# A change to a kernel

A Trainium2 kernel in Tile for eight cores. Each change is traced through the code before it is run; then its result is given, and at the end why.

## The inputs

From the reference program:

~~~python
kernel_name = 'mk_adj_preln_d2_adj_512_a450c2'
def setup_float32(seed: int = 0):
    np.random.seed(seed)
    _w = jnp.asarray
    def _rec_inputs():
        import jax
        import jax.numpy as jnp
        _gk = jax.random.key(0)
        x = -0.0002928 + 1 * jax.random.normal(jax.random.fold_in(_gk, 1), (128, 128, 512), jnp.float32)
        _a = jax.random.bernoulli(jax.random.fold_in(_gk, 2), 0.03125, (128, 128, 128))
        _a = jnp.logical_or(_a, jnp.swapaxes(_a, -1, -2))
        _a = jnp.logical_or(_a, jnp.eye(128, dtype=bool))
        _af = _a.astype(jnp.float32)
        _af = _af * jax.random.uniform(jax.random.fold_in(_gk, 3), (128, 128, 128), jnp.float32, 0.05, 1)
        adj = _af
        _nm = jnp.ones((128, 128), dtype=bool)
        nodemask = jnp.where(_nm, 1.0, 0.0).astype(jnp.float32)
        return x, adj, nodemask
    x, adj, nodemask = _rec_inputs()
    def _L0_gnn_setup():
        import jax, jax.numpy as jnp
        import numpy as np
        B, N, DIN, DOUT, K = (4, 2048, 512, 512, 3)
        key = jax.random.key(0)
        ks = jax.random.split(key, 8)
        X = jax.random.normal(ks[0], (B, N, DIN), dtype=jnp.float32)
        A = jax.random.uniform(ks[1], (B, N, N), dtype=jnp.float32)
        Wv = jax.random.normal(ks[2], (DIN, DOUT), dtype=jnp.float32) * 0.02
        bv = jax.random.normal(ks[3], (DOUT,), dtype=jnp.float32) * 0.02
        aw = jax.random.normal(ks[4], (2 * DOUT, 1), dtype=jnp.float32) * 0.05
        ab = jax.random.normal(ks[5], (1,), dtype=jnp.float32) * 0.05
        Wk = jax.random.normal(ks[6], (K, DIN, DOUT), dtype=jnp.float32) * 0.02
        bk = jax.random.normal(ks[7], (K, DOUT), dtype=jnp.float32) * 0.02
        return {'X': X, 'A': A, 'Wv': Wv, 'bv': bv, 'aw': aw, 'ab': ab, 'Wk': Wk, 'bk': bk}
    _L0_gnn_all = _L0_gnn_setup()
    _L0_gnn_in = {k: v for k, v in _L0_gnn_all.items() if k in ('Wv', 'bv', 'aw', 'ab', 'Wk', 'bk', )}
    del _L0_gnn_all
    def _L1_gnn_setup():
        import jax, jax.numpy as jnp
        import numpy as np
        B, N, IN_DIM, ATT_DIM = (2, 8192, 512, 512)
        key = jax.random.key(0)
        k1, k2, k3, k4 = jax.random.split(key, 4)
        X = jax.random.normal(k1, (B, N, IN_DIM), dtype=jnp.float32)
        adj = jax.random.uniform(k2, (B, N, N), dtype=jnp.float32)
        mask = jnp.ones((B, N), dtype=jnp.float32)
        Wqk = jax.random.normal(k3, (IN_DIM, 2 * ATT_DIM), dtype=jnp.float32) / np.sqrt(IN_DIM)
        Wv = jax.random.normal(k4, (IN_DIM, IN_DIM), dtype=jnp.float32) / np.sqrt(IN_DIM)
        return {'X': X, 'adj': adj, 'mask': mask, 'Wqk': Wqk, 'Wv': Wv}
    _L1_gnn_all = _L1_gnn_setup()
    _L1_gnn_in = {k: v for k, v in _L1_gnn_all.items() if k in ('Wqk', 'Wv', )}
    del _L1_gnn_all
    return {
        "x": x,
        "adj": adj,
        "nodemask": nodemask,
        "L0_gnn_Wv": _L0_gnn_in["Wv"],
        "L0_gnn_bv": _L0_gnn_in["bv"],
        "L0_gnn_aw": _L0_gnn_in["aw"],
        "L0_gnn_ab": _L0_gnn_in["ab"],
        "L0_gnn_Wk": _L0_gnn_in["Wk"],
        "L0_gnn_bk": _L0_gnn_in["bk"],
        "L1_gnn_Wqk": _L1_gnn_in["Wqk"],
        "L1_gnn_Wv": _L1_gnn_in["Wv"],
    }
def setup_inputs():
    return {k: jnp.asarray(v).astype(jnp.bfloat16) for k, v in setup_float32(0).items()}
~~~

## The kernel

This version passes the check below. Lines that stand in the diff are not repeated here, as marked.

~~~python
from contextlib import ExitStack
from concourse import bass, mybir
from concourse.libnrt import ArmIdentity, PhysicalAddress, get_dma_mask_from_physical
from concourse.masks import make_identity
BF = mybir.dt.bfloat16
F32 = mybir.dt.float32
ALU = mybir.AluOpType
ACT = mybir.ActivationFunctionType
AX = mybir.AxisListType
ET = mybir.EngineType
NB = 16
D = 512
# ... lines 13 to 22 stand in the diff
        "x": (c, None, None),
        "adj": (c, None, None),
        "nodemask": (c, None),
    }
def _phys_by_logical():
    phys = {}
    for k in range(512):
        a = ArmIdentity(k, n=512)
        phys[(a.node_id_4, a.logical)] = a.pa.phys
    return phys
class St:
    pass
def kernel(tc, ins, outs):
    nc = tc.nc
    x_d, adj_d, mask_d = ins["x"], ins["adj"], ins["nodemask"]
    out_d = outs[0]
    NG = len(GROUPS)
    with ExitStack() as es:
        def pool(name, bufs, **kw):
            return es.enter_context(tc.tile_pool(name=name, bufs=bufs, **kw))
        const = pool("const", 1)
        work = pool("work", 2)
        accp = pool("acc", 4, space=bass.MemoryType.PSUM)
        trp = pool("trp", 2, space=bass.MemoryType.PSUM)
        smp = pool("smp", 2, space=bass.MemoryType.PSUM)
# ... lines 48 to 117 stand in the diff
                for c in range(KC):
                    nc.tensor.matmul(pu[:, 2 * k:2 * k + 2], lhsT=wvT[:, c, k * 128:(k + 1) * 128], rhs=awr[:, c, :],
                                     start=(c == 0), stop=(c == KC - 1))
            nc.vector.tensor_copy(u[:].rearrange("p k t -> p (k t)"), pu[:, 0:8])
            pc = smp.tile([128, D], F32, name="sm")
            for t in range(2):
                for c in range(KC):
                    nc.tensor.matmul(pc[:, 0:1], lhsT=bvb[:, c, :], rhs=awbv[:, t * 4 + c:t * 4 + c + 1],
                                     start=(t == 0 and c == 0), stop=(t == 1 and c == KC - 1))
# ... lines 127 to 145 stand in the diff
            st = work.tile([128, 6], F32, name=name + "st", bufs=4)
            nc.vector.bn_stats(st[:], xin)
            nc.vector.bn_aggr(q.mv[:, b, :], st[:])
        def ln_rstd(q, name):
            n = q.n
            q.rstd = work.tile([128, GN], F32, name=name + "rs")
            nc.vector.tensor_scalar(q.rstd[:, 0:n], q.mv[:, 0:n, 1], LN_EPS, None, ALU.add)
            nc.gpsimd.tensor_tensor(q.rstd[:, 0:n], q.rstd[:, 0:n], mhalf[:, 0:n], ALU.pow)
        def ln_norm(q, xin, name):
            hs = []
            for b in range(q.n):
                h = work.tile([128, D], BF, name=name + "h", bufs=4)
                nc.vector.tensor_scalar(h[:], xin[b], q.mv[:, b, 0:1], q.rstd[:, b:b + 1], ALU.subtract, ALU.mult)
# ... lines 159 to 185 stand in the diff
                xb = work.tile([128, D], F32, name="xb", bufs=4)
                nc.gpsimd.tensor_tensor(xb[:], q.x[b], bsum[:], ALU.add)
                q.xb.append(xb)
        def l0_s(g):
            q = G[g]
            n = q.n
# ... lines 192 to 227 stand in the diff
            nc.scalar.copy(q.TT[:, 0:q.n, :], ptt[:, 0:q.n, :])
        def l0_Y(g, b):
# ... lines 230 to 236 stand in the diff
        def l0_Z(g, b):
# ... lines 238 to 244 stand in the diff
            q.z.append(z)
        def l0_H(g, b):
# ... lines 247 to 258 stand in the diff
                ln_rstd(q, "b")
        def l1_norm(g):
# ... lines 261 to 290 stand in the diff
            pw = smp.tile([128, D], F32, name="sm")
            nc.tensor.transpose(pw[0:n, 0:128], q.w[:, 0:n], identf[:])
            wr = work.tile([GN, 128], F32, name="wr")
            nc.vector.scalar_tensor_tensor(wr[0:n, :], pw[0:n, 0:128], INV_SCALE, maskr[0:n, g, :], ALU.mult, ALU.mult)
            mx = work.tile([GN, 4], F32, name="mx")
# ... lines 296 to 304 stand in the diff
            pp = smp.tile([128, D], F32, name="sm")
# ... lines 306 to 318 stand in the diff
            lo, hi = G[g].s, G[g].s + G[g].n
            for wv, (s0, n) in enumerate(WAVES):
                if lo < s0 + n <= hi:
                    send(wv)
        phys_of = _phys_by_logical()
        out_v = out_d[:, :, :].rearrange("(r b) i d -> i r b d", r=8)
        out_f = out_d[:, :, :].rearrange("(r b) i d -> r (b i d)", r=8)
        def send(wv):
            s0, n = WAVES[wv]
            sem = cc.sems[wv]
            sv = xt[:, s0:s0 + n, :]
# ... lines 330 to 337 stand in the diff
                    nc.sync.dma_start(out=out_v[:, 0, s0:s0 + n, :], in_=sv)
                    cc.wait_inc(sem, inc, acquire=[recv[wv][:]])
                    if wv < DRAM_WAVES:
                        nc.sync.dma_start(out=out_f[1:8, s0 * 128 * D:(s0 + n) * 128 * D],
                                          in_=recv[wv][:].rearrange("r b i d -> r (b i d)"))
                    else:
                        for b in range(n):
                            nc.sync.dma_start(out=out_v[:, 1:8, s0 + b, :], in_=recv[wv][:, :, b, :])
                else:
                    tgt = phys_of[(arm.node_id_4, arm.logical - rank)]
                    pa = PhysicalAddress.from_phys(tgt, node_id=arm.node_id_4)
                    dst = (recv[wv][rank - 1, :, :, :].rearrange("b i d -> i b d") if wv < DRAM_WAVES
                           else recv[wv][:, rank - 1, :, :])
                    cc.remote_dma(dst, sv, remote_sem=sem, pid=pa.pnc, routing_id=pa.rid,
                                  dma_engine_mask=get_dma_mask_from_physical(arm.pa.phys, tgt))
        def prep_pool():
            nc.gpsimd.tensor_tensor(bsum[:], bk[:, 0, :], bk[:, 1, :], ALU.add)
            nc.gpsimd.tensor_tensor(bsum[:], bsum[:], bk[:, 2, :], ALU.add)
        def prep_adjm(g):
# ... lines 357 to 438 stand in the diff
~~~

## The check

Each version is built for the chip and then run in the instruction-level simulator with its race detector on. The run must end, and the outputs must be finite and agree with the reference within bounds. A version can fail by a data race, a semaphore race, a deadlock, NaN or inf, wrong values, a read of memory that it has not written, or a refusal by the build. The simulator fills memory that was never written with NaN and refuses most reads of bytes that still belong to an earlier tile. Tile gives a tile its slot at its first write; tiles of one tag take their slots in the order in which the code first writes them, while other ready work may be reordered; a deadlock over slots is found when the kernel is built.

## Change 1, to the kernel above

~~~diff
--- before.py
+++ after.py
@@ -13,10 +13,10 @@
 KC = D // 128
 LN_EPS = 1e-5
 INV_SCALE = 1.0 / (512.0 ** 0.5)
-GROUPS = [(2 * i, 2) for i in range(8)]
-WAVES = [(0, 2), (2, 2), (4, 2), (6, 2), (8, 2), (10, 2), (12, 1), (13, 1), (14, 1), (15, 1)]
-DRAM_WAVES = 3
 GN = 2
+GROUPS = [(2 * i, 2) for i in range(7)] + [(14, 1), (15, 1)]
+WAVES = [(2 * i, 2) for i in range(6)] + [(b, 1) for b in range(12, 16)]
+DRAM_WAVES = 2
 def input_shard_spec():
     c = ("core_a", "core_b", "hbm")
     return {
@@ -48,70 +48,76 @@
         dpool = pool("dland", 1, space=bass.MemoryType.DRAM)
         recv = [const.tile([128, 7, n, D], BF, name=f"recv{i}") if i >= DRAM_WAVES else
                 dpool.tile([7, n, 128, D], BF, name=f"recv{i}") for i, (s, n) in enumerate(WAVES)]
+        Mt = const.tile([128, KC, 8, 64], BF, name="Mt")
         cc = es.enter_context(tc.collective(
-            replica_groups=[list(range(8))], shared_outs=[r[:] for r in recv], sems=len(WAVES)))
+            replica_groups=[list(range(8))], shared_outs=[r[:] for r in recv] + [Mt[:]], sems=len(WAVES) + 1))
         xt = const.tile([128, NB, D], BF, name="xt")
         adj = const.tile([128, NB, 128], BF, name="adj")
         adjm = const.tile([128, NB, 128], BF, name="adjm")
         maskr = const.tile([GN, NG, 128], BF, name="maskr")
         wk = [const.tile([128, KC, D], BF, name=f"wk{i}") for i in range(3)]
         wv0 = const.tile([128, KC, D], BF, name="wv0")
-        wqk = const.tile([128, KC, 2 * D], BF, name="wqk")
+        wq = const.tile([128, KC, D], BF, name="wq")
+        wks = const.tile([64, D], BF, name="wks")
         wv1 = const.tile([128, KC, D], BF, name="wv1")
         rows = const.tile([12, 128], BF, name="rows")
         bk = const.tile([128, 3, D], BF, name="bk")
         abt = const.tile([128, 1], BF, name="abt")
         wview = lambda w: w.rearrange("(k p) c -> p k c", p=128)
         bview = lambda t, a, b: t[a:b, :, :].rearrange("b i d -> i b d")
+        sp, aq = nc.sync, nc.scalar
+        sp.dma_start(out=xt[:, 0, :], in_=x_d[0, :, :])
+        sp.dma_start(out=xt[:, 1, :], in_=x_d[1, :, :])
+        aq.dma_start(out=rows[0:8, :], in_=ins["L0_gnn_aw"][:, :].rearrange("(r c) o -> r (c o)", c=128))
+        sp.dma_start(out=wv0[:], in_=wview(ins["L0_gnn_Wv"][:, :]))
+        aq.dma_start(out=rows[8:12, :], in_=ins["L0_gnn_bv"][:].rearrange("(r c) -> r c", c=128))
+        sp.dma_start(out=wk[2][:], in_=wview(ins["L0_gnn_Wk"][2, :, :]))
+        aq.dma_start(out=abt[:], in_=ins["L0_gnn_ab"][:].partition_broadcast(128))
+        sp.dma_start(out=adj[:, 0:4, :], in_=bview(adj_d, 0, 4))
+        sp.dma_start(out=wq[:], in_=wview(ins["L1_gnn_Wqk"][:, 0:D]))
+        spid = nc.sync.partition_id()
+        sp.dma_start(out=wks[:], in_=ins["L1_gnn_Wqk"][bass.ds(spid * 64, 64), D:2 * D])
+        sp.dma_start(out=xt[:, 2:4, :], in_=bview(x_d, 2, 4))
+        sp.dma_start(out=wk[1][:], in_=wview(ins["L0_gnn_Wk"][1, :, :]))
+        sp.dma_start(out=wk[0][:], in_=wview(ins["L0_gnn_Wk"][0, :, :]))
+        sp.dma_start(out=bk[:], in_=ins["L0_gnn_bk"][:, :].partition_broadcast(128))
+        sp.dma_start(out=xt[:, 4:6, :], in_=bview(x_d, 4, 6))
+        sp.dma_start(out=adjm[:], in_=mask_d[:, :].partition_broadcast(128))
+        sp.dma_start(out=wv1[:], in_=wview(ins["L1_gnn_Wv"][:, :]))
+        sp.dma_start(out=xt[:, 6:10, :], in_=bview(x_d, 6, 10))
+        sp.dma_start(out=adj[:, 4:, :], in_=bview(adj_d, 4, NB))
+        sp.dma_start(out=xt[:, 10:NB, :], in_=bview(x_d, 10, NB))
+        for g, (s, n) in enumerate(GROUPS):
+            sp.dma_start(out=maskr[0:n, g, :], in_=mask_d[s:s + n, :])
         ident = const.tile([128, 128], BF, name="ident")
         make_identity(nc, ident[:])
         mhalf = const.tile([128, 4], F32, name="mhalf")
         nc.gpsimd.memset(mhalf[:], -0.5)
         identf = const.tile([128, 128], F32, name="identf")
-        nc.gpsimd.tensor_copy(identf[:], ident[:])
-        nc.sync.dma_start(out=xt[:, 0, :], in_=x_d[0, :, :])
-        nc.scalar.dma_start(out=wv0[:], in_=wview(ins["L0_gnn_Wv"][:, :]))
-        nc.sync.dma_start(out=xt[:, 1, :], in_=x_d[1, :, :])
-        nc.scalar.dma_start(out=rows[0:8, :], in_=ins["L0_gnn_aw"][:, :].rearrange("(r c) o -> r (c o)", c=128))
-        nc.sync.dma_start(out=rows[8:12, :], in_=ins["L0_gnn_bv"][:].rearrange("(r c) -> r c", c=128))
-        nc.sync.dma_start(out=wk[2][:], in_=wview(ins["L0_gnn_Wk"][2, :, :]))
-        nc.sync.dma_start(out=abt[:], in_=ins["L0_gnn_ab"][:].partition_broadcast(128))
-        nc.sync.dma_start(out=adj[:, 0:6, :], in_=bview(adj_d, 0, 6))
-        nc.sync.dma_start(out=wk[1][:], in_=wview(ins["L0_gnn_Wk"][1, :, :]))
-        nc.sync.dma_start(out=wqk[:], in_=wview(ins["L1_gnn_Wqk"][:, :]))
-        nc.sync.dma_start(out=wk[0][:], in_=wview(ins["L0_gnn_Wk"][0, :, :]))
-        nc.sync.dma_start(out=xt[:, 2:6, :], in_=bview(x_d, 2, 6))
-        nc.sync.dma_start(out=bk[:], in_=ins["L0_gnn_bk"][:, :].partition_broadcast(128))
-        nc.sync.dma_start(out=adjm[:], in_=mask_d[:, :].partition_broadcast(128))
-        for g, (s, n) in enumerate(GROUPS):
-            nc.sync.dma_start(out=maskr[0:n, g, :], in_=mask_d[s:s + n, :])
-        nc.sync.dma_start(out=wv1[:], in_=wview(ins["L1_gnn_Wv"][:, :]))
-        nc.sync.dma_start(out=xt[:, 6:10, :], in_=bview(x_d, 6, 10))
-        nc.sync.dma_start(out=adj[:, 6:, :], in_=bview(adj_d, 6, NB))
-        nc.sync.dma_start(out=xt[:, 10:NB, :], in_=bview(x_d, 10, NB))
         awbv = const.tile([128, 12], BF, name="awbv")
         u = const.tile([128, KC, 2], BF, name="u")
         c0 = const.tile([128, 2], F32, name="c0")
         bsum = const.tile([128, D], F32, name="bsum")
-        M = const.tile([128, KC, D], BF, name="M")
-        def transpose_w(wt, cofs, dst):
+        bs = lambda b: slice(b * 128, (b + 1) * 128)
+        def transpose_w(wt, dst):
             for half in range(2):
                 p = trp.tile([128, 2, KC, 128], BF, name="tr")
                 for ci in range(2):
                     cch = half * 2 + ci
                     for k in range(KC):
-                        nc.tensor.transpose(p[:, ci, k, :], wt[:, k, cofs + cch * 128:cofs + (cch + 1) * 128], ident[:])
-                nc.scalar.copy(dst[:, half * 2:half * 2 + 2, :], p[:].rearrange("p a k c -> p a (k c)"))
+                        nc.tensor.transpose(p[:, ci, k, :], wt[:, k, cch * 128:(cch + 1) * 128], ident[:])
+                (nc.scalar.copy if half == 0 else nc.vector.tensor_copy)(
+                    dst[:, half * 2:half * 2 + 2, :], p[:].rearrange("p a k c -> p a (k c)"))
         def prep_u1():
             pt = trp.tile([128, 1024], BF, name="tr")
             nc.tensor.transpose(pt[:, 0:12], rows[:, :], ident[0:12, 0:12])
             nc.vector.tensor_copy(awbv[:], pt[:, 0:12])
-            wvT = work.tile([128, KC, D], BF, name="ahT")
-            transpose_w(wv0, 0, wvT)
-            bvb = work.tile([128, KC, 128], BF, name="ez")
+            wvT = work.tile([128, KC, D], BF, name="wT", bufs=1)
+            transpose_w(wv0, wvT)
+            return wvT
+        def prep_u2(wvT):
+            bvb = work.tile([128, KC, 128], BF, name="bvb", bufs=1)
             nc.vector.tensor_copy(bvb[:], awbv[:, 8:12].unsqueeze(2).to_broadcast([128, KC, 128]))
-            return wvT, bvb
-        def prep_u2(wvT, bvb):
             awr = awbv[:, 0:8].rearrange("p (t k) -> p k t", t=2)
             pu = smp.tile([128, D], F32, name="sm")
             for k in range(KC):
@@ -127,19 +133,30 @@
             nc.vector.tensor_tensor(c0[:, 0:1], pc[:, 0:1], abt[:], ALU.add)
             nc.vector.tensor_scalar(c0[:, 1:2], c0[:, 0:1], 0.2, None, ALU.mult)
         def prep_M1():
-            wqT = work.tile([128, KC, D], BF, name="bhT")
-            wkT = work.tile([128, KC, D], BF, name="bhT")
-            transpose_w(wqk, 0, wqT)
-            transpose_w(wqk, D, wkT)
+            wqT = work.tile([128, KC, D], BF, name="wT", bufs=1)
+            transpose_w(wq, wqT)
+            p = trp.tile([128, KC, 64], BF, name="tr")
+            for k in range(KC):
+                nc.tensor.transpose(p[:, k, :], wks[:, k * 128:(k + 1) * 128], ident[0:64, 0:64])
+            wkT = work.tile([128, KC, 64], BF, name="wksT", bufs=1)
+            nc.scalar.copy(wkT[:], p[:])
             return wqT, wkT
         def prep_M2(wqT, wkT):
-            for k in range(KC):
-                p = accp.tile([128, D], F32, name="acc")
+            p = accp.tile([128, KC, 64], F32, name="acc")
+            for k in range(KC):
                 for a in range(KC):
-                    nc.tensor.matmul(p[:], lhsT=wqT[:, a, k * 128:(k + 1) * 128], rhs=wkT[:, a, :],
+                    nc.tensor.matmul(p[:, k, :], lhsT=wqT[:, a, k * 128:(k + 1) * 128], rhs=wkT[:, a, :],
                                      start=(a == 0), stop=(a == KC - 1))
-                nc.scalar.copy(M[:, k, :], p[:])
-        bs = lambda b: slice(b * 128, (b + 1) * 128)
+            mine = work.tile([128, KC, 64], BF, name="mine", bufs=1)
+            nc.scalar.copy(mine[:], p[:])
+            sem = cc.sems[len(WAVES)]
+            inc = cc.remote_dma_broadcast_einops(Mt[:], mine[:], remote_sem=sem, repeat="R p k c -> S p k R c")
+            cc.wait_inc(sem, inc, acquire=[Mt[:]])
+        G = [St() for _ in range(NG)]
+        for g, (s, n) in enumerate(GROUPS):
+            G[g].s, G[g].n = s, n
+            G[g].x = [xt[:, s + b, :] for b in range(n)]
+            G[g].x1, G[g].t, G[g].xb, G[g].y, G[g].z = [], [], [], [], []
         def ln_stats(q, b, xin, name):
             if b == 0:
                 q.mv = work.tile([128, GN, 2], F32, name=name + "mv")
@@ -159,27 +176,30 @@
                 hs.append(h)
             return hs
         def tr(hs, name):
-            n = len(hs)
             hT = work.tile([128, KC, GN * 128], BF, name=name + "hT")
-            p = trp.tile([128, 2, KC, 128], BF, name="tr")
-            for b in range(n):
+            for b in range(len(hs)):
+                p = trp.tile([128, KC, 128], BF, name="tr")
                 for k in range(KC):
-                    nc.tensor.transpose(p[:, b, k, :], hs[b][:, k * 128:(k + 1) * 128], ident[:])
-                nc.scalar.activation(hT[:, :, b * 128:(b + 1) * 128], p[:, b, :, :], ACT.Relu)
+                    nc.tensor.transpose(p[:, k, :], hs[b][:, k * 128:(k + 1) * 128], ident[:])
+                nc.scalar.activation(hT[:, :, bs(b)], p[:], ACT.Relu)
             return hT
-        G = [St() for _ in range(NG)]
-        for g, (s, n) in enumerate(GROUPS):
-            G[g].s, G[g].n = s, n
-            G[g].x = [xt[:, s + b, :] for b in range(n)]
-            G[g].x1, G[g].xb, G[g].y, G[g].z = [], [], [], []
-        def l0_ln(g):
+        def l0_ln1(g):
             q = G[g]
             for b in range(q.n):
                 ln_stats(q, b, q.x[b], "a")
             ln_rstd(q, "a")
-            q.h = ln_norm(q, q.x, "a")
+        def l0_ln2(g):
+            G[g].h = ln_norm(G[g], G[g].x, "a")
         def l0_tr(g):
-            G[g].hT = tr(G[g].h, "a")
+            q = G[g]
+            q.hT = []
+            for b in range(q.n):
+                hT = work.tile([128, KC, 128], BF, name="ahT", bufs=4)
+                p = trp.tile([128, KC, 128], BF, name="tr")
+                for k in range(KC):
+                    nc.tensor.transpose(p[:, k, :], q.h[b][:, k * 128:(k + 1) * 128], ident[:])
+                nc.scalar.activation(hT[:], p[:], ACT.Relu)
+                q.hT.append(hT)
         def l0_xb(g):
             q = G[g]
             for b in range(q.n):
@@ -192,36 +212,47 @@
             ps = smp.tile([128, D], F32, name="sm")
             for b in range(n):
                 for k in range(KC):
-                    nc.tensor.matmul(ps[:, 2 * b:2 * b + 2], lhsT=q.hT[:, k, bs(b)], rhs=u[:, k, :],
+                    nc.tensor.matmul(ps[:, 2 * b:2 * b + 2], lhsT=q.hT[b][:, k, :], rhs=u[:, k, :],
                                      start=(k == 0), stop=(k == KC - 1))
-            sT = work.tile([128, GN, 2], BF, name="s")
-            nc.vector.tensor_copy(sT[:, 0:n, :], ps[:, 0:2 * n].rearrange("p (b t) -> p b t", t=2))
-            q.sT = sT
+            q.ps = ps
+        def l0_s2(g):
+            q = G[g]
+            n = q.n
+            pv = q.ps[:, 0:2 * n].rearrange("p (b t) -> p b t", t=2)
+            q.sj = work.tile([128, GN], BF, name="sj")
+            nc.vector.tensor_copy(q.sj[:, 0:n], pv[:, :, 0])
+            q.si = work.tile([128, 2, GN], F32, name="si")
+            nc.vector.tensor_scalar(q.si[:, 0, 0:n], pv[:, :, 1], c0[:, 0:1], None, ALU.add)
+            nc.vector.tensor_scalar(q.si[:, 1, 0:n], q.si[:, 0, 0:n], 0.2, None, ALU.mult)
         def l0_pre(g):
             q = G[g]
             n = q.n
-            pre = smp.tile([128, GN, 128], F32, name="sm")
-            for b in range(n):
-                nc.tensor.matmul(pre[:, b, :], lhsT=q.sT[:, b, 0:1].to_broadcast([128, 128]), rhs=ident[:], start=True, stop=False)
-                nc.tensor.matmul(pre[:, b, :], lhsT=ident[:], rhs=q.sT[:, b, 1:2].to_broadcast([128, 128]), start=False, stop=True)
-            ez = work.tile([128, GN, 128], BF, name="ez")
-            nc.scalar.activation(ez[:, 0:n, :], pre[:, 0:n, :], ACT.Exp, bias=c0[:, 0:1])
-            ez2 = work.tile([128, GN, 128], BF, name="ez2")
-            nc.scalar.activation(ez2[:, 0:n, :], pre[:, 0:n, :], ACT.Exp, bias=c0[:, 1:2], scale=0.2)
+            pre = smp.tile([128, 4, 128], F32, name="sm")
+            for b in range(n):
+                nc.tensor.matmul(pre[:, b, :], lhsT=q.sj[:, b:b + 1].to_broadcast([128, 128]), rhs=ident[:],
+                                 start=True, stop=True)
+            q.ez = work.tile([128, GN, 128], BF, name="ez")
+            q.ez2 = work.tile([128, GN, 128], BF, name="ez2")
+            for b in range(n):
+                nc.scalar.activation(q.ez[:, b, :], pre[:, b, :], ACT.Exp, bias=q.si[:, 0, b:b + 1])
+                nc.scalar.activation(q.ez2[:, b, :], pre[:, b, :], ACT.Exp, bias=q.si[:, 1, b:b + 1], scale=0.2)
+        def l0_T(g):
+            q = G[g]
+            n = q.n
+            ez, ez2 = q.ez, q.ez2
             al = work.tile([128, GN, 128], BF, name="al")
             nc.vector.tensor_tensor(ez[:, 0:n, :], ez[:, 0:n, :], ez2[:, 0:n, :], ALU.max)
-            nc.vector.tensor_tensor(al[:, 0:n, :], ez[:, 0:n, :], adj[:, q.s:q.s + n, :], ALU.mult)
             rs = work.tile([128, GN], F32, name="rs")
-            nc.vector.tensor_reduce(rs[:, 0:n], al[:, 0:n, :], AX.X, ALU.add)
-            nc.vector.tensor_scalar(rs[:, 0:n], rs[:, 0:n], 1e-12, None, ALU.add)
+            for b in range(n):
+                nc.vector.tensor_tensor_reduce(al[:, b, :], ez[:, b, :], adj[:, q.s + b, :], 1.0, 1e-12,
+                                               ALU.mult, ALU.add, rs[:, b:b + 1])
             nc.vector.reciprocal(rs[:, 0:n], rs[:, 0:n])
-            T = work.tile([128, GN, 128], BF, name="T")
-            for b in range(n):
-                nc.vector.tensor_scalar(T[:, b, :], al[:, b, :], rs[:, b:b + 1], None, ALU.mult)
-            q.T = T
+            q.T = work.tile([128, GN, 128], BF, name="T")
+            for b in range(n):
+                nc.vector.tensor_scalar(q.T[:, b, :], al[:, b, :], rs[:, b:b + 1], None, ALU.mult)
         def l0_TT(g):
             q = G[g]
-            ptt = trp.tile([128, 8, 128], BF, name="tr")
+            ptt = trp.tile([128, KC, 128], BF, name="tr")
             for b in range(q.n):
                 nc.tensor.transpose(ptt[:, b, :], q.T[:, b, :], ident[:])
             q.TT = work.tile([128, GN, 128], BF, name="TT")
@@ -230,7 +261,7 @@
             q = G[g]
             p = accp.tile([128, D], F32, name="acc")
             for k in range(KC):
-                nc.tensor.matmul(p[:], lhsT=q.hT[:, k, bs(b)], rhs=wk[2][:, k, :], start=(k == 0), stop=(k == KC - 1))
+                nc.tensor.matmul(p[:], lhsT=q.hT[b][:, k, :], rhs=wk[2][:, k, :], start=(k == 0), stop=(k == KC - 1))
             y = work.tile([128, D], BF, name="y", bufs=4)
             nc.scalar.copy(y[:], p[:])
             q.y.append(y)
@@ -238,7 +269,7 @@
             q = G[g]
             p = accp.tile([128, D], F32, name="acc")
             for k in range(KC):
-                nc.tensor.matmul(p[:], lhsT=q.hT[:, k, bs(b)], rhs=wk[1][:, k, :], start=(k == 0), stop=False)
+                nc.tensor.matmul(p[:], lhsT=q.hT[b][:, k, :], rhs=wk[1][:, k, :], start=(k == 0), stop=False)
             nc.tensor.matmul(p[:], lhsT=q.TT[:, b, :], rhs=q.y[b][:], start=False, stop=True)
             z = work.tile([128, D], BF, name="z", bufs=4)
             nc.scalar.copy(z[:], p[:])
@@ -247,12 +278,15 @@
             q = G[g]
             p = accp.tile([128, D], F32, name="acc")
             for k in range(KC):
-                nc.tensor.matmul(p[:], lhsT=q.hT[:, k, bs(b)], rhs=wk[0][:, k, :], start=(k == 0), stop=False)
+                nc.tensor.matmul(p[:], lhsT=q.hT[b][:, k, :], rhs=wk[0][:, k, :], start=(k == 0), stop=False)
             nc.tensor.matmul(p[:], lhsT=q.TT[:, b, :], rhs=q.z[b][:], start=False, stop=True)
             t = work.tile([128, D], BF, name="t", bufs=3)
             nc.vector.tensor_tensor(t[:], p[:], q.xb[b][:], ALU.add)
+            q.t.append(t)
+        def l0_x1(g, b):
+            q = G[g]
             x1 = work.tile([128, D], BF, name="x1", bufs=6)
-            nc.vector.tensor_tensor(x1[:], t[:], q.x[b], ALU.max)
+            nc.vector.tensor_tensor(x1[:], q.t[b][:], q.x[b], ALU.max)
             q.x1.append(x1)
             ln_stats(q, b, x1[:], "b")
             if b == q.n - 1:
@@ -261,30 +295,31 @@
             G[g].h2 = ln_norm(G[g], [t[:] for t in G[g].x1], "b")
         def l1_tr(g):
             G[g].h2T = tr(G[g].h2, "b")
-        def l1_G(g):
+        def l1_G(g, half):
             q = G[g]
             w = q.n * 128
-            per = D // w
-            q.GT = work.tile([128, KC, GN * 128], BF, name="GT")
-            for e0 in range(0, KC, per):
-                p = accp.tile([128, per, w], F32, name="acc")
-                for e in range(per):
-                    for k in range(KC):
-                        nc.tensor.matmul(p[:, e, :], lhsT=M[:, k, (e0 + e) * 128:(e0 + e + 1) * 128], rhs=q.h2T[:, k, 0:w],
-                                         start=(k == 0), stop=(k == KC - 1))
-                nc.scalar.copy(q.GT[:, e0:e0 + per, 0:w], p[:])
+            if half == 0:
+                q.GT = work.tile([128, KC, GN * 128], BF, name="GT")
+            p = accp.tile([128, 2, w], F32, name="acc")
+            e0 = half * 2
+            for e in range(2):
+                for k in range(KC):
+                    nc.tensor.matmul(p[:, e, :], lhsT=Mt[:, k, 2 * (e0 + e):2 * (e0 + e) + 2, :].rearrange("p r c -> p (r c)"),
+                                     rhs=q.h2T[:, k, 0:w], start=(k == 0), stop=(k == KC - 1))
+            nc.scalar.copy(q.GT[:, e0:e0 + 2, 0:w], p[:])
         def l1_S(g):
             q = G[g]
             n = q.n
-            pS = smp.tile([128, GN, 128], F32, name="sm")
+            pS = smp.tile([128, 4, 128], F32, name="sm")
             for b in range(n):
                 for e in range(KC):
                     nc.tensor.matmul(pS[:, b, :], lhsT=q.GT[:, e, bs(b)], rhs=q.h2T[:, e, bs(b)],
                                      start=(e == 0), stop=(e == KC - 1))
-            sm = work.tile([128, GN, 128], F32, name="sm_")
-            nc.vector.tensor_tensor(sm[:, 0:n, :], pS[:, 0:n, :], adjm[:, q.s:q.s + n, :], ALU.mult)
+            sm = work.tile([128, GN, 128], BF, name="sm_")
             q.w = work.tile([128, GN], F32, name="w")
-            nc.vector.tensor_reduce(q.w[:, 0:n], sm[:, 0:n, :], AX.X, ALU.add)
+            for b in range(n):
+                nc.vector.tensor_tensor_reduce(sm[:, b, :], pS[:, b, :], adjm[:, q.s + b, :], 1.0, 0.0,
+                                               ALU.mult, ALU.add, q.w[:, b:b + 1])
         def l1_pw(g):
             q = G[g]
             n = q.n
@@ -296,9 +331,12 @@
             nc.vector.tensor_reduce(mx[0:n, 0:1], wr[0:n, :], AX.X, ALU.max, negate=True)
             er = work.tile([GN, 128], F32, name="er")
             nc.scalar.activation(er[0:n, :], wr[0:n, :], ACT.Exp, bias=mx[0:n, 0:1], accum_out=mx[0:n, 1:2])
-            nc.vector.reciprocal(mx[0:n, 2:3], mx[0:n, 1:2])
-            nc.vector.tensor_scalar(er[0:n, :], er[0:n, :], mx[0:n, 2:3], None, ALU.mult)
-            q.er = er
+            q.er, q.mx = er, mx
+        def l1_sf(g):
+            q = G[g]
+            n = q.n
+            nc.vector.reciprocal(q.mx[0:n, 2:3], q.mx[0:n, 1:2])
+            nc.vector.tensor_scalar(q.er[0:n, :], q.er[0:n, :], q.mx[0:n, 2:3], None, ALU.mult)
         def l1_pp(g):
             q = G[g]
             n = q.n
@@ -306,13 +344,13 @@
             nc.tensor.transpose(pp[:, 0:n], q.er[0:n, :], identf[0:n, 0:n])
             q.p = work.tile([128, GN], F32, name="p")
             nc.vector.tensor_copy(q.p[:, 0:n], pp[:, 0:n])
-        def l1_v_mm(g, b):
+        def l1_v(g, b):
             q = G[g]
             p = accp.tile([128, D], F32, name="acc")
             for k in range(KC):
                 nc.tensor.matmul(p[:], lhsT=q.h2T[:, k, bs(b)], rhs=wv1[:, k, :], start=(k == 0), stop=(k == KC - 1))
             return p
-        def l1_v_out(g, b, p):
+        def l1_out(g, b, p):
             q = G[g]
             nc.vector.scalar_tensor_tensor(q.x[b], p[:], q.p[:, b:b + 1], q.x1[b][:], ALU.mult, ALU.add)
         def sends(g):
@@ -330,8 +368,6 @@
             for arm in tc.SwitchCoreId([ET.Pool, ET.SP]):
                 rank = arm.logical % 8
                 if rank == 0:
-                    if wv == 0:
-                        cc.wait_entry_barrier(synchronizes=[r[:] for r in recv])
                     inc = 0
                     for r in range(1, 8):
                         inc += bin(get_dma_mask_from_physical(phys_of[(arm.node_id_4, arm.logical + r)], arm.pa.phys)).count("1")
@@ -357,82 +393,163 @@
             q = G[g]
             sl = slice(q.s, q.s + q.n)
             nc.gpsimd.tensor_tensor(adjm[:, sl, :], adj[:, sl, :], adjm[:, sl, :], ALU.mult)
-        def v_pair(g, b):
-            l1_v_out(g, b, l1_v_mm(g, b))
-        with tc.manual_schedule(engines={ET.PE}):
-            l0_ln(0)
-            up = prep_u1()
+        with tc.manual_schedule(engines={ET.PE, ET.DVE, ET.Activation, ET.Pool}):
+            def step(g, p, nxs, y=True):
+                if y:
+                    l0_Y(g, 0)
+                    l0_TT(g)
+                    l0_Y(g, 1)
+                l1_tr(p)
+                for nx in nxs:
+                    l0_ln1(nx)
+                l0_Z(g, 0)
+                l1_G(p, 0)
+                for nx in nxs:
+                    l0_ln2(nx)
+                l1_G(p, 1)
+                l0_Z(g, 1)
+                l1_S(p)
+                for nx in nxs:
+                    l0_tr(nx)
+                l0_H(g, 0)
+                l1_pw(p)
+                for nx in nxs:
+                    l0_s(nx)
+                l0_x1(g, 0)
+                l1_sf(p)
+                for nx in nxs:
+                    l0_s2(nx)
+                l0_H(g, 1)
+                l0_x1(g, 1)
+                for nx in nxs:
+                    l0_pre(nx)
+                v0 = l1_v(p, 0)
+                v1 = l1_v(p, 1)
+                l1_pp(p)
+                for nx in nxs:
+                    l0_T(nx)
+                l1_norm(g)
+                l1_out(p, 0, v0)
+                l1_out(p, 1, v1)
+                for nx in nxs:
+                    l0_xb(nx)
+                    prep_adjm(nx)
+                sends(p)
+            l0_ln1(0)
+            l0_ln2(0)
+            wvT = prep_u1()
+            nc.gpsimd.tensor_copy(identf[:], ident[:])
             l0_tr(0)
-            prep_u2(*up)
             l0_Y(0, 0)
+            prep_u2(wvT)
             l0_s(0)
+            l0_s2(0)
             l0_Y(0, 1)
             l0_pre(0)
+            l0_ln1(1)
+            l0_T(0)
+            l0_ln2(1)
+            mt = prep_M1()
+            l0_tr(1)
+            prep_M2(*mt)
+            l0_s(1)
+            l0_s2(1)
+            l0_Y(1, 0)
+            l0_Y(1, 1)
+            l0_TT(0)
             prep_pool()
-            l0_ln(1)
             l0_xb(0)
-            mt = prep_M1()
+            l0_Z(0, 0)
+            l0_pre(1)
+            l0_Z(0, 1)
+            l0_T(1)
+            l0_H(0, 0)
+            l0_x1(0, 0)
+            l0_TT(1)
+            l0_H(0, 1)
+            l0_x1(0, 1)
+            l0_ln1(2)
+            l1_norm(0)
+            l0_ln2(2)
             prep_adjm(0)
-            l0_tr(1)
-            l0_TT(0)
-            l0_Z(0, 0)
-            l0_Z(0, 1)
-            l0_s(1)
-            l0_H(0, 0)
-            l0_H(0, 1)
-            l0_pre(1)
-            l1_norm(0)
             l0_xb(1)
             prep_adjm(1)
-            prep_M2(*mt)
-            for g in range(1, NG):
-                p1 = g - 1
-                nx = g + 1 if g + 1 < NG else None
-                l0_Y(g, 0)
-                l0_Y(g, 1)
-                l0_TT(g)
-                l1_tr(p1)
-                l0_Z(g, 0)
-                if nx is not None:
-                    l0_ln(nx)
-                    l1_G(p1)
-                    l0_Z(g, 1)
-                    l1_S(p1)
-                    l0_tr(nx)
-                    l0_H(g, 0)
-                    l1_pw(p1)
-                    l0_s(nx)
-                    l0_H(g, 1)
-                    l0_pre(nx)
-                    l1_norm(g)
-                    l0_xb(nx)
-                    prep_adjm(nx)
-                    v0 = l1_v_mm(p1, 0)
-                    l1_pp(p1)
-                    l1_v_out(p1, 0, v0)
-                    v_pair(p1, 1)
-                    sends(p1)
-                else:
-                    l0_Z(g, 1)
-                    l0_H(g, 0)
-                    l0_H(g, 1)
-                    l1_G(p1)
-                    l1_norm(g)
-                    v0 = l1_v_mm(p1, 0)
-                    l1_S(p1)
-                    l1_tr(g)
-                    v1 = l1_v_mm(p1, 1)
-                    l1_pw(p1)
-                    l1_G(g)
-                    l1_pp(p1)
-                    l1_v_out(p1, 0, v0)
-                    l1_v_out(p1, 1, v1)
-                    sends(p1)
-                    l1_S(g)
-                    v0 = l1_v_mm(g, 0)
-                    l1_pw(g)
-                    v1 = l1_v_mm(g, 1)
-                    l1_pp(g)
-                    l1_v_out(g, 0, v0)
-                    l1_v_out(g, 1, v1)
-                    sends(g)
+            l0_Z(1, 0)
+            l0_Z(1, 1)
+            l0_tr(2)
+            l0_s(2)
+            l0_s2(2)
+            l1_tr(0)
+            l0_H(1, 0)
+            l0_x1(1, 0)
+            l1_G(0, 0)
+            l0_pre(2)
+            l1_G(0, 1)
+            l0_H(1, 1)
+            l0_T(2)
+            l1_S(0)
+            l0_x1(1, 1)
+            v0 = l1_v(0, 0)
+            l1_pw(0)
+            v1 = l1_v(0, 1)
+            l1_sf(0)
+            l1_norm(1)
+            l0_xb(2)
+            prep_adjm(2)
+            l0_Y(2, 0)
+            l1_pp(0)
+            l1_out(0, 0, v0)
+            l1_out(0, 1, v1)
+            sends(0)
+            l0_TT(2)
+            l0_Y(2, 1)
+            step(2, 1, [3], y=False)
+            step(3, 2, [4])
+            step(4, 3, [5])
+            step(5, 4, [6])
+            step(6, 5, [7, 8])
+            A, B, p = 7, 8, 6
+            l0_Y(A, 0)
+            l0_TT(A)
+            l0_Y(B, 0)
+            l0_TT(B)
+            l0_Z(A, 0)
+            l1_tr(p)
+            l0_H(A, 0)
+            l0_x1(A, 0)
+            l1_norm(A)
+            l0_Z(B, 0)
+            l1_G(p, 0)
+            l1_G(p, 1)
+            l0_H(B, 0)
+            l1_S(p)
+            l0_x1(B, 0)
+            l1_tr(A)
+            v0 = l1_v(p, 0)
+            l1_pw(p)
+            l1_G(A, 0)
+            l1_G(A, 1)
+            l1_norm(B)
+            l1_sf(p)
+            v1 = l1_v(p, 1)
+            l1_pp(p)
+            l1_out(p, 0, v0)
+            l1_out(p, 1, v1)
+            sends(p)
+            l1_tr(B)
+            l1_S(A)
+            l1_G(B, 0)
+            l1_pw(A)
+            l1_G(B, 1)
+            l1_sf(A)
+            va = l1_v(A, 0)
+            l1_S(B)
+            l1_pp(A)
+            l1_out(A, 0, va)
+            sends(A)
+            l1_pw(B)
+            vb = l1_v(B, 0)
+            l1_sf(B)
+            l1_pp(B)
+            l1_out(B, 0, vb)
+            sends(B)
~~~

### Trace

1. Hunks in order.
- Constants: `GROUPS` becomes 7 pairs plus (14,1),(15,1), so NG=9. `WAVES` stays 6 pairs plus 4 singles, written differently. `DRAM_WAVES` 3→2.
- Setup: shared `Mt`, one more semaphore, `wq`/`wks` for `wqk`, loads reordered, `M` gone.
- Preparation: tags `wT`, `bvb`, `wksT`, `mine`. `prep_M2` computes 64 columns per core and broadcasts them.
- LN/transposes: `l0_ln1`/`l0_ln2`; per-batch `ahT` tiles, 4 slots.
- `l0_s2`, `l0_pre`, `l0_T`: bias replaces a matmul; `tensor_tensor_reduce` replaces three operations.
- `l0_H`/`l0_x1`, `l1_G` halves, `l1_pw`/`l1_sf` are split.
- `send`: `wait_entry_barrier` removed.
- Schedule: PE, DVE, Activation and Pool all in written order.

2. Do groups and waves match? `lo < s0 + n <= hi`: group 0 (0,2) sends wave 0; group 6 (12,14) sends waves 6 and 7, ending at 13 and 14; groups 7 and 8 send waves 8 and 9. Each of the 10 waves goes once. `maskr[0:n, g, :]` has nine columns from `NG`, so g=8 is inside.

3. Does SBUF still fit? Two-batch SBUF receives are 7·2·1024=14336 bytes and there are now four; four singles are 7168 each: 86016.
- Other large constants: Mt 4096, xt 16384, adj and adjm 8192, maskr 2304, wk 12288, wv0/wq/wv1 12288, wks 1024, rows 256, bk 3072, ident and identf 768, bsum 2048. Five small tiles at 32 bytes give 160. Constants: 148896.
- Work: ah, ahT, bh, bhT, wT 20480; bvb, wksT, mine 2048; xb 8192; ez, ez2, al, T, TT 5120; y and z 8192; t 3072; x1 6144; GT 4096; sm_ 1024; wr and er 2048; small tags 896. Work: 61312.
- Total 210208. The Trainium skill's SBUF page gives 224 KiB less 16 KiB of descriptor scratch, about 208 KiB. The printed tiles leave about 2,600 bytes.

4. PSUM: `accp` 4, `trp` 2, `smp` 2 make eight banks. The largest `tr` tile is 2·4·128·2=2048 bytes, one bank. `p` in `prep_M2` is 4·64·4=1024 bytes.

5. `prep_M2` opens four groups in one bank with `start=(a == 0)`. Does a later start spoil an earlier group? The Trainium skill's PSUM page says the flag clears bits and not data. Group k finishes all four matmuls before k+1 starts, on disjoint columns, so finished sums remain.

6. Is the sharded product the old M? `wks` is rows `spid*64` to +64 of the K half; each transpose takes [64,128] with a 64×64 identity to [128,64]. Column c on core r is therefore M's column 64r+c. "R p k c -> S p k R c" places it at Mt[:, k, r, c]. `Mt[:, k, 2 * (e0 + e):2 * (e0 + e) + 2, :]` flattens to columns 128(e0+e) through +127, the block the old code read. This needs `partition_id` to number cores 0–7 in R's order; the helper's body is not printed.

7. Who orders the reads of `Mt`? `cc.wait_inc(sem, inc, acquire=[Mt[:]])` precedes the first `l1_G(0, 0)`, and its acquire names the whole tile. The semaphore is `cc.sems[len(WAVES)]`, index 10 of 11, used by no wave. `mine` is filled by an Activation copy before the broadcast reads it and has no later writer.

8. The removed barrier ran only on rank 0, which formerly sent nothing. Can a wave reach `recv` early? Every core now takes part in the broadcast and waits for it before any `sends`. A peer that reaches wave 0 has received rank 0's contribution, so rank 0 has entered. Whether the broadcast itself performs the entry handshake is in the collective's unseen code; the printed lines show no contradiction. `recv` has no local writer, and its readers stay behind `cc.wait_inc(sem, inc, acquire=[recv[wv][:]])`.

9. With four engines in written order, can a slot wait reach a release written later?
- `wT`, one slot: wvT is last read in `prep_u2`, before `prep_M1`.
- `ahT`, four slots: `l0_tr(2)` reuses group 0 tiles, last read in `l0_H(0, 1)`, earlier. In step(6), `l0_tr(7)` and `l0_tr(8)` take group 5's slots, last read in step(5).
- `sm`, two slots, step(6): pS, pw, ps7, ps8, pre7, pre8, pp. ps7 follows pS's reduce, ps8 follows pw's read; both `l0_s2` calls precede pre7.
- `ez`, `T`: groups 7 and 8 take two slots after `l0_T(6)` and `l0_TT(6)`.

10. Tail: `acc` goes v0, GA0, GA1, v1, then GB0, which needs one of their four slots; the copy of GA0 and `l1_out(p, 0, v0)` are both written before `l1_G(B, 0)`. `bhT` for B replaces p's, last read by `l1_v(p, 1)`, earlier. `GT` for B replaces p's after `l1_S(p)`. `x1`, six slots, holds at most two groups. `xb(3)` follows `l0_H(1, 1)`. No cycle appears.

11. Cross-core: Pool waits for all broadcasts in `prep_M2`, and each contribution needs, apart from any entry handshake, only local work written earlier. Rank 0's Pool then waits per wave, but other ranks need nothing more from it. That makes no loop.

12. Attention arithmetic: formerly s0[j]+s1[i]+c0. Now the matmul gives s0[j], and bias `si[:,0]` is s1[i]+c0. The 0.2 branch uses `scale=0.2` with bias 0.2(s1+c0), so values agree.

13. `tensor_tensor_reduce` has SBUF inputs in `l0_T`, and one PSUM (`pS`) plus one SBUF input in `l1_S`, within the one-PSUM-input limit of the Trainium skill's PSUM page. Accumulators `rs` and `q.w` are F32; 1e-12 is the initial term replacing the old add, 0.0 the other. `q.si` is written before `l0_pre` reads it, `q.mx` before `l1_sf`, `q.t` before `l0_x1`.

14. First uses: `identf` is written before `l1_pw`; `bsum` before `l0_xb(0)`, itself before `l0_H(0, 0)`. `prep_adjm(g)` precedes each `l1_S(g)`: 0 and 1 in the prologue, 7 and 8 in step(6). `TT(0)` precedes `l0_Z(0, 0)`.

15. Weighing: no fault follows from the printed lines. The riskiest new access is the remote write and read of `Mt`, closed locally by the acquiring `wait_inc`; its entry handshake is the chief uncertainty, followed by the thin SBUF margin. The forecast is that the version will pass.

Verdict before the run: it passes the check (chance of passing: 73 in 100).

### Result

The version passed the check.

## Why change 1 passed

A near version deadlocked:

~~~text
concourse.bass_interp.DeadlockException: Deadlock detected!
Tile ahT_5022 (needed by I-5028, InstActivation from kernel.py::184) is waiting for a slot of tag 'ahT' (without tag= or offset=, a tile's tag is its name) of pool 'work' (bufs=2); all of that tag's slots are held by ahT_4100, ahT_5015.
If the tiles on a line above must be live at the same time, raise bufs= for their tag or give some of them another tag.
Core 0, ins I-5044, InstActivation from kernel.py::325 deadlocked waiting for instruction I-5028, InstActivation from kernel.py::184 to start in instruction I-5044
[cut]
~~~

From that version to this one (the hunks that bear on the fault; 2 others are left out):

~~~diff
--- before.py
+++ after.py
@@ -192,5 +192,13 @@
             G[g].h = ln_norm(G[g], G[g].x, "a")
         def l0_tr(g):
-            G[g].hT = tr(G[g].h, "a")
+            q = G[g]
+            q.hT = []
+            for b in range(q.n):
+                hT = work.tile([128, KC, 128], BF, name="ahT", bufs=4)
+                p = trp.tile([128, KC, 128], BF, name="tr")
+                for k in range(KC):
+                    nc.tensor.transpose(p[:, k, :], q.h[b][:, k * 128:(k + 1) * 128], ident[:])
+                nc.scalar.activation(hT[:], p[:], ACT.Relu)
+                q.hT.append(hT)
         def l0_xb(g):
             q = G[g]
@@ -205,5 +213,5 @@
             for b in range(n):
                 for k in range(KC):
-                    nc.tensor.matmul(ps[:, 2 * b:2 * b + 2], lhsT=q.hT[:, k, bs(b)], rhs=u[:, k, :],
+                    nc.tensor.matmul(ps[:, 2 * b:2 * b + 2], lhsT=q.hT[b][:, k, :], rhs=u[:, k, :],
                                      start=(k == 0), stop=(k == KC - 1))
             q.ps = ps
@@ -271,5 +279,5 @@
             p = accp.tile([128, D], F32, name="acc")
             for k in range(KC):
-                nc.tensor.matmul(p[:], lhsT=q.hT[:, k, bs(b)], rhs=wk[0][:, k, :], start=(k == 0), stop=False)
+                nc.tensor.matmul(p[:], lhsT=q.hT[b][:, k, :], rhs=wk[0][:, k, :], start=(k == 0), stop=False)
             nc.tensor.matmul(p[:], lhsT=q.TT[:, b, :], rhs=q.z[b][:], start=False, stop=True)
             t = work.tile([128, D], BF, name="t", bufs=3)
~~~

The likeliest place to break is `step(6, 5, [7, 8])`, the only step that prepares two groups. `l0_tr(7)` and `l0_tr(8)` are both written before `l0_H(6, 1)`, which still reads group 6's `hT`.

This version uses `work.tile([128, KC, 128], BF, name="ahT", bufs=4)`. Group 6 holds two slots, and groups 7 and 8 take one each, on slots group 5 finished with in step(5). The four slots are exactly enough.

The near version made one pair-sized tile per group with two slots. The message says `ahT_5022` waits while `ahT_4100` and `ahT_5015` hold both; likely these are groups 8, 6 and 7. Group 6's slot is freed only after `l0_H(6, 1)`. In PE's written order that stands behind `l0_s(8)`, which reads the tile that cannot start. On Activation, I-5028, the Relu of `tr`, blocks I-5044, likely the Exp of `l1_pw`.

The rule comes from the message and the schedule: under a fixed engine order, a slot's last reader must not stand behind an instruction that needs that slot. Both layouts take 4096 bytes, so the split costs no space.

The trace in hindsight. The forecast was right. Step 9 decided it: groups 7 and 8 take group 5's `ahT` slots.

Step 8, "waits for it before any sends", is false as a wait: `cc.wait_inc`, as called here, holds no engine. The order runs through data, from `Mt` through `l1_G` and `l1_out` to the sent `xt`. Step 11, "Pool waits for all broadcasts" and "rank 0's Pool then waits per wave", is false for the same reason; later accesses to the acquired buffers wait. Step 10, "holds at most two groups", is false: in the tail groups 6, 7 and 8 hold x1 together, four tiles of six slots.

Steps 6 and 8 rested on unprinted broadcast and entry-handshake code, step 13 on the operand meaning of `tensor_tensor_reduce`. The pass settles these and the margin of about 2,600 bytes for the build and simulator only; the chip was not run.

To carry over. When a fixed engine order prepares two groups in one step, count every tile of the tag still to be read at that point against `bufs`, and, if they exceed it, check for each slot that is needed again that its last reader is not written behind, and does not depend on work written behind, the first write or a reader of the tile that needs it.
